# A change to a kernel

A Trainium2 kernel in Tile. Each change is traced through the code before it is run; then its result is given, and at the end why.

## The inputs

From the reference program:

~~~python
kernel_name = 'mk_conv_attn_hybrid_d2_conv_nchw384_2a8d00'
~~~

The reference program's inputs, by name, type and shape:

~~~text
x: float32 [8, 384, 32, 32]
L0_conv_qkv_w: float32 [384, 1152]
L0_conv_qkv_b: float32 [1152]
L0_conv_proj_w: float32 [384, 384]
L0_conv_proj_b: float32 [384]
L0_conv_mlp_w1: float32 [2, 192]
L0_conv_mlp_b1: float32 [192]
L0_conv_mlp_w2: float32 [192, 8]
L0_conv_mlp_b2: float32 [8]
L1_attn_qkv_w: float32 [1152, 384]
L1_attn_proj_w: float32 [384, 384]
L1_attn_proj_b: float32 [384]
L1_ffn_W1: float32 [1536, 384]
L1_ffn_b1: float32 [1536]
L1_ffn_W2: float32 [384, 1536]
L1_ffn_b2: float32 [384]
~~~

## The kernel

This version passes the check below. Parts that the changes do not touch are left out, as marked.

~~~python
from contextlib import ExitStack
import concourse.bass as bass
import concourse.tile as tile
from concourse import bass_isa, mybir
from concourse._compat import with_exitstack
from concourse.bass import ts
from concourse.masks import make_identity
F32 = mybir.dt.float32
F32R = mybir.dt.float32r
AF = mybir.ActivationFunctionType
ALU = mybir.AluOpType
AX = mybir.AxisListType
PSUM = bass.MemoryType.PSUM
DRAM = bass.MemoryType.DRAM
P = 128
QP = P // 2
B, C, IH, IW = 8, 384, 32, 32
N = IH * IW
KC = C // P
MT = N // P
HALF = 512
NH = N // HALF
H0, D0 = 8, 48
S0 = 64
NP0 = H0 // 2
NF0 = NP0 - 1
FR = D0 // NF0
HID = 192
HC = HID // 2
RW = 2 * IW - 1
NREL = RW * RW
QROWS = P // IW
GW = 2 * IH - QROWS
GROUPS = 32
H1, D1 = 6, 64
NP1 = H1 // 2
FF = 4 * C
FC = FF // P
# ... lines 39 to 42 left out
LAG = 2
class _Later:
    def __init__(self):
        self.due = []
    def after(self, steps, work):
        self.due.append([steps, work])
    def step(self):
# ... lines 50 to 66 left out
class _Shared:
    def __init__(self, tc, ctx):
# ... lines 69 to 73 left out
        self.ones = self.pool.tile([P, P], F32, tag="ones", name="ones")
        nc.gpsimd.memset(self.ones, 1.0)
    def mm2(self, name):
        return self.ps.tile([P, NH, HALF], F32, tag="p", name=name)
    def image(self, name):
        return self.pool.tile([P, KC, N], F32, tag="x", name=name)
    def weights(self, name):
        return self.pool.tile([P, KC * 3 * C], F32, tag="w", name=name)
class _Weights:
    def __init__(self, tc, ins, ready, shared):
        self.nc, self.ins, self.ready, self.shared = tc.nc, ins, ready, shared
    def load(self, here, mean):
        self.w = here.rearrange("p (k c) -> p k c", k=KC)
        self.mean = mean
        self.nc.scalar.dma_start(
            self.w, self.ins["L1_attn_qkv_wT"].rearrange("(k p) c -> p k c", p=P)
        )
# ... lines 91 to 95 left out
        for at in range(0, 3 * C, 2 * HALF):
# ... lines 97 to 106 left out
        for at, n, pm in self.sums:
# ... lines 108 to 121 left out
        self.nc, self.ready, self.x1, self.shared = tc.nc, ready, x1, shared
# ... lines 123 to 129 left out
def _layer0(tc, ins, x1, sums, shared, weights, beside):
# ... lines 131 to 133 left out
    kept = keep.enter_context(tc.tile_pool(name="a_kept", bufs=1, side="right"))
    with ExitStack() as ctx:
        const = ctx.enter_context(tc.tile_pool(name="a_const", bufs=1))
        qkp = ctx.enter_context(tc.tile_pool(name="a_qk", bufs=NP0))
        ep = ctx.enter_context(tc.tile_pool(name="a_e", bufs=9))
        small = ctx.enter_context(tc.tile_pool(name="a_small", bufs=2))
        dram = keep.enter_context(tc.tile_pool(name="a_dram", bufs=2, space=DRAM))
        mm2 = shared.mm2
        rsqrt = shared.rsqrt
        def etile(name, shape=(P, N)):
            return ep.tile(list(shape), F32, tag="e", name=name)
        def flat2(t):
            return t.rearrange("p h q -> p (h q)")
        later = _Later()
        over = kept.tile([P, 1], F32, tag="over", name="over")
        nc.gpsimd.memset(over, -1.0)
        SP = S0 - D0
        v = const.tile([P, MT, H0, S0], F32, tag="v", name="v")
        nc.gpsimd.memset(v, 1.0)
        def backwards(last, *dims):
            dims = [(1, n) if isinstance(n, int) else n for n in dims]
            return bass.AP(last.tensor, last.offset, [last.ap[0]] + [[-s, n] for s, n in dims])
# ... lines 156 to 162 left out
        b2 = const.tile([P, 1], F32, tag="b2", name="b2")
        nc.vector.memset(rel[:, QL:], 0.0)
        nc.vector.memset(w2, 0.0)
        nc.vector.memset(b2, 0.0)
        for r in range(2):
            src = ins["rel"]
            nc.scalar.dma_start(
                rel[r:P:QT, 0:QL], bass.AP(src.tensor, src.offset + r * NREL, [[QN, P // QT], [1, QL]])
            )
            src = ins["L0_conv_mlp_w1"]
            nc.scalar.dma_start(
                w1[r:P:QT], bass.AP(src.tensor, src.offset + r * HID, [[0, P // QT], [1, HID]])
            )
        def load_hidden_rest():
            with nc.allow_non_contiguous_dma(reason="a bias, once"):
                nc.scalar.dma_start(
                    w2[:, :, 0:H0], ins["L0_conv_mlp_w2"].rearrange("(k p) h -> p k h", p=HC)
                )
            for g in range(P // QT):
                nc.scalar.dma_start(b2[g * QT : g * QT + H0], ins["L0_conv_mlp_b2"].unsqueeze(1))
        table = dram.tile([H0, NREL], F32, tag="table", name="table", bufs=1)
        def load(b):
            t = shared.image(f"xn{b}")
            for k in range(KC):
                nc.sync.dma_start(t[:, k], x[b, ts(k, P)].rearrange("p h w -> p (h w)"))
            return t
        first = load(0)
        with nc.allow_non_contiguous_dma(reason="a bias, once"):
            nc.sync.dma_start(b1, ins["L0_conv_mlp_b1"].rearrange("(k p) -> p k", p=HC))
        grow = const.tile([P, H0, GW, IW], F32, tag="grow", name="grow")
        assert FR == S0 - D0
        both = shared.weights("w0")
        wqk = both[:, 0 : KC * 2 * C].rearrange(
            "p (k s h d) -> p k s h d", k=KC, s=2, d=S0
        )
        wv = both[:, KC * 2 * C :].rearrange("p (k c) -> p k c", k=KC)
        bqk = const.tile([P, 2, NF0], F32, tag="bqk", name="bqk")
        bv = const.tile([P, C], F32, tag="bv", name="bv")
        wp = kept.tile([P, NF0, C], F32, tag="wp", name="wp")
# ... lines 202 to 204 left out
        qkv_w, qkv_b = ins["L0_conv_qkv_w"], ins["L0_conv_qkv_b"]
        raw = grow.rearrange("p h w x -> p (h w x)")[:, 0 : KC * 2 * C].rearrange(
            "p (k s c) -> p k s c", k=KC, s=2
        )
        nc.sync.dma_start(
            raw.rearrange("p k s c -> p k (s c)"),
            qkv_w[:, 0 : 2 * C].rearrange("(k p) c -> p k c", p=P),
        )
        late = grow[:, H0 - 3 :].rearrange("p h w x -> p (h w x)")
        early = late[:, GW * IW : GW * IW + KC * 3 * C], late[:, 0 : 3 * C]
        def place_weights_qk():
            whole = 2 * NF0 * D0
            for s in range(2):
                nc.vector.tensor_copy(
                    wqk[:, :, s, :, 0:D0],
                    raw[:, :, s, 0:whole].rearrange("p k (h d) -> p k h d", d=D0),
                )
                for j in range(2):
                    at = whole + j * D0
                    nc.vector.tensor_copy(
                        wqk[:, :, s, j::2, D0:S0],
                        raw[:, :, s, at : at + D0].rearrange("p k (c d) -> p k c d", d=FR),
# ... lines 227 to 238 stand in the diff
                                    qkv_b.tensor, qkv_b.offset + s * C + at, [[1, n], [step, NF0]]
                                ),
                            )
        def load_weights_v_out():
            nc.scalar.dma_start(wv, qkv_w[:, 2 * C : 3 * C].rearrange("(k p) c -> p k c", p=P))
            nc.scalar.dma_start(bv, qkv_b[2 * C : 3 * C].partition_broadcast(P))
            pw = ins["L0_conv_proj_w"]
            for j in range(2):
                last = (2 * NF0 + j) * D0
                for row, n, at, step in (
                    (j * S0 + SP, D0, j * D0, 2 * D0),
                    (j * S0, FR, last, FR),
                ):
                    nc.scalar.dma_start(
                        wp[row : row + n],
                        bass.AP(
                            pw.tensor, pw.offset + at * C, [[C, n], [step * C, NF0], [1, C]]
                        ),
                    )
                nc.scalar.dma_start(wl[j * S0 + SP : (j + 1) * S0], pw[last : last + D0])
            with nc.allow_non_contiguous_dma(reason="a bias, once"):
# ... lines 260 to 270 stand in the diff
                            ph[0:HC, i], w1[g * QT : g * QT + 2, ts(k, HC)],
                            rel[g * QT : g * QT + 2, ts(r, HALF)], start=True, stop=True,
                        )
                    hid = etile(f"hid{r}{k}{a}", (HC, 2, HALF))
                    nc.scalar.activation(
                        hid.rearrange("p i q -> p (i q)"), ph[0:HC].rearrange("p i q -> p (i q)"),
                        AF.Gelu, bias=b1[:, k : k + 1],
                    )
                    hids[k, a] = hid
            return hids
        tiny = const.tile([P, 2], F32, tag="tiny", name="tiny")
# ... lines 282 to 287 stand in the diff
                        pb[ts(g, QT), 0], w2[:, k, :], hids[k, g // 2][:, g % 2],
# ... lines 289 to 295 stand in the diff
                nc.sync.dma_start(
                    table[:, NREL - at - n : NREL - at],
                    part[g * QT : g * QT + H0, HALF - n : HALF],
                )
        def grow_load(h, c, staged):
            run = (WR - 1) * RW + IW
            wide = oT[:, staged, 0 : WR * RW] if staged else etile(f"wide{h}_{c}", (P, WR * RW))
            for dy in range(QROWS):
                src = table[h : h + 1, :]
                at = src.offset + NREL - 1 - (WR * (c + 1) + QROWS - 2 - dy) * RW - 2 * (IW - 1)
                nc.sync.dma_start(
                    wide[ts(dy, IW), 0:run], bass.AP(src.tensor, at, [[1, IW], [1, run]])
                )
            return wide
        def grow_turn(h, c, wide):
            last = (WR - 1) * RW + IW - 1
            turned = backwards(wide[:, last : last + 1], (RW, WR), IW)
            if c % 2 == 0:
                nc.scalar.copy(grow[:, h, ts(c, WR), :], turned)
            else:
                nc.vector.tensor_copy(grow[:, h, ts(c, WR), :], turned)
        def group_norm(b, xn):
            stats = small.tile([P, KC, NH, 6], F32, tag="gst", name=f"gst{b}")
            there = dram.tile([C, NH * 6], F32, tag="there", name=f"there{b}")
            back = dram.tile([C, 2], F32, tag="back", name=f"back{b}")
            gs = small.tile([GROUPS, C // GROUPS * NH, 6], F32, tag="gs", name=f"gs{b}")
            mv = small.tile([GROUPS, 2], F32, tag="gmv", name=f"gmv{b}")
            of = small.tile([GROUPS, C // GROUPS, 2], F32, tag="gof", name=f"gof{b}")
            sc = small.tile([P, KC, 2], F32, tag="gsc", name=f"gsc{b}")
            def measure(k):
                for h in range(NH):
# ... lines 327 to 337 left out
            def scatter():
# ... lines 339 to 344 left out
                nc.gpsimd.tensor_copy(of, mv.unsqueeze(1).to_broadcast([GROUPS, C // GROUPS, 2]))
# ... lines 346 to 359 left out
        def project_qk(b, xn):
# ... lines 361 to 363 left out
            for pair in range(NF0):
                t = qk[pair]
                for s in range(2):
                    pq = mm2(f"pq{b}_{pair}_{s}")
                    for k in range(KC):
                        for h in range(NH):
# ... lines 370 to 377 left out
                    bias = bqk[:, s, pair : pair + 1]
                    if s == 0:
                        nc.vector.tensor_scalar(
                            t[:, s], flat2(pq), bias, D0**-0.5, ALU.add, ALU.mult
                        )
                    else:
                        nc.scalar.activation(t[:, s], flat2(pq), AF.Identity, bias=bias)
# ... lines 385 to 408 left out
        def scores(b, qk, u, weigh):
            pair, h, m2 = u
            s = [mm2(f"s{b}_{pair}_{h}_{m2}_{j}") for j in range(2)]
            for i in range(2):
                for c in range(2):
                    for j in range(2):
                        rows = slice(j * S0, j * S0 + D0)
# ... lines 416 to 434 left out
        def weigh(b, u, es):
            pair, h, m2 = u
            if m2 == 0:
                acc[b, pair] = mm2(f"o{b}_{pair}_{h}")
            po = acc[b, pair]
            for i in range(2):
                for r in range(2):
                    keys = ts(r, QP)
                    for j in range(2):
                        nc.tensor.matmul(
                            po[ts(j, S0), r], v[keys, 2 * m2 + i, 2 * pair + j, :],
                            es[j][keys, ts(i, HALF)], start=(m2 == 0 and i == 0),
                            stop=(m2 == MT // 2 - 1 and i == 1),
                        )
            if m2 < MT // 2 - 1:
                return None
            o = oT[:, pair, ts(h, HALF)]
            nc.scalar.copy(o, po[:, 0])
            def finish():
                nc.vector.tensor_add(o, po[:, 1], o)
                if h == NH - 1:
                    divide(b, pair)
            return finish
        def divide(b, pair):
            o = oT[:, pair]
            sd = dram.tile([2, N], F32, tag="sd", name=f"sd{b}_{pair}")
            rd = dram.tile([2, N], F32, tag="rd", name=f"rd{b}_{pair}")
            mine = sums[:, b, pair]
            inv = kept.tile([P, 2 * N // P], F32, tag="inv", name=f"inv{b}_{pair}", bufs=2)
            for j in range(2):
                nc.sync.dma_start(sd[j : j + 1], oT[j * S0 : j * S0 + 1, pair])
            with nc.allow_non_contiguous_dma(reason="sums"):
                nc.sync.dma_start(mine, sd.rearrange("j (p c) -> (j p) c", c=2 * N // P))
                nc.gpsimd.tensor_tensor(inv, mine, over.to_broadcast([P, 2 * N // P]), ALU.pow)
                nc.sync.dma_start(rd.rearrange("j (p c) -> (j p) c", c=2 * N // P), inv)
            rb = []
            def spread():
                rb.append(kept.tile([P, N], F32, tag="rb", name=f"rb{b}_{pair}"))
                for j in range(2):
                    nc.sync.dma_start(rb[0][ts(j, S0)], rd[j].partition_broadcast(S0))
                later.after(2, multiply)
            def multiply():
                nc.gpsimd.tensor_mul(o, o, rb[0])
                if b == B - 1:
                    if pair < NF0:
                        for j in range(2):
                            nc.gpsimd.memset(oT[j * S0 : j * S0 + SP, pair], 0.0)
                elif pair == NF0:
                    for c in range(NF0):
                        for j in range(2):
                            row = j * S0 + SP + c * FR
                            nc.sync.dma_start(
                                oT[j * S0 : j * S0 + SP, c], oT[row : row + FR, pair]
                            )
            later.after(2 if pair == NF0 else 3, spread)
        pps = {}
        def products(b, m, pairs):
            if (b, m) not in pps:
                pps[b, m] = mm2(f"pp{b}_{m}")
            for k in pairs:
                for h in range(NH):
                    nc.tensor.matmul(
                        pps[b, m][:, h], (wp[:, k] if k < NF0 else wl)[:, ts(m, P)],
                        oT[:, k, ts(h, HALF)],
                        start=(k == 0), stop=(k == (NF0 if b == B - 1 else NF0 - 1)),
                    )
        def residuals(b, temp):
            res = []
            for m in range(KC):
                res.append(temp(f"res{b}_{m}"))
                nc.sync.dma_start(res[m], x[b, ts(m, P)].rearrange("p h w -> p (h w)"))
            return res
        def project_out(b, res, pairs):
            for m in range(KC):
                products(b, m, pairs)
                nc.vector.scalar_tensor_tensor(
                    res[m], flat2(pps[b, m]), bp[:, m : m + 1], res[m], ALU.add, ALU.add
                )
                nc.sync.dma_start(x1[b][ts(m, P), :], res[m])
        units = [
            (pair, h, m2) for pair in range(NP0) for h in range(NH) for m2 in range(MT // 2)
        ]
        stages = group_norm(0, first)
        for stage in stages[:3]:
            stage()
        place_weights_qk()
        nc.scalar.activation(tiny[:, 1:2], tiny[:, 0:1], AF.Gelu)
# ... lines 522 to 534 stand in the diff
                for at, work in ((4, weights.subtract), (6, weights.heads)) for k in range(KC)
            ), (9, weights.store),
        ):
            later.after(at, work)
        parts = [(h, c) for h in range(H0) for c in range(4)]
        waiting = []
        def grow_loads(n, staged=None):
            for _ in range(n):
                part = parts.pop(0)
                waiting.append((*part, grow_load(*part, staged)))
        def grow_turns(n):
# ... lines 546 to 553 stand in the diff
        qk = project_qk(0, first)
        project_v(0, first)
        for b in range(B):
            held = []
            for i, u in enumerate(units):
                done = held.pop(0) if len(held) == LAG else None
                held.append(
                    (u, scores(b, qk, u, lambda: weigh(b, *done) if done else None))
                )
                if i == (8 if b == 0 else 1) and b + 1 < B:
                    xn = load(b + 1)
                    for at, stage in zip((5, 6, 7, 10, 13), group_norm(b + 1, xn)):
                        later.after(at, stage)
                if i == 3 and b > 0:
                    project_out(b - 1, residuals(b - 1, etile), range(NF0))
                if b == B - 1:
                    for at, work in beside:
                        if at == i:
                            work()
                later.step()
            if b + 1 < B:
                qk = project_qk(b + 1, xn)
            for done in held:
                finish = weigh(b, *done)
# ... lines 578 to 581 left out
        for m in range(KC):
            products(B - 1, m, range(NF0))
        later.finish()
    def load_rest(temp):
        rest.extend(residuals(B - 1, temp))
    def finish():
        project_out(B - 1, rest, range(NF0, NP0))
# ... lines 589 to 591 left out
def _range_check(tc, sums, flag, temp):
# ... lines 593 to 595 left out
    def over():
        good.append(temp("good"))
# ... lines 598 to 600 left out
    def worst():
        nc.vector.tensor_scalar(good[0], good[0], -1.0, 1.0, ALU.mult, ALU.add)
        bad.extend((temp("bad"), temp("worst")))
# ... lines 604 to 611 left out
def _layer0_shifted(tc, ins, x1):
    nc = tc.nc
    x = ins["x"]
    with ExitStack() as ctx:
        const = ctx.enter_context(tc.tile_pool(name="g_const", bufs=1))
# ... lines 617 to 622 left out
        wqk = const.tile([P, KC, 2, H0, S0], F32, tag="wqk", name="wqk")
# ... lines 624 to 632 left out
        for k in range(KC):
            for s in range(2):
                nc.sync.dma_start(
                    wqk[:, k, s, :, 0:D0],
                    qkv_w[ts(k, P), ts(s, C)].rearrange("p (h d) -> p h d", d=D0),
                )
        nc.sync.dma_start(wv, qkv_w[:, 2 * C : 3 * C].rearrange("(k p) c -> p k c", p=P))
        nc.sync.dma_start(bv, qkv_b[2 * C : 3 * C].partition_broadcast(P))
        for h in range(H0):
            rows = slice((h % 2) * S0, (h % 2) * S0 + D0)
            for s in range(2):
                at = s * C + h * D0
# ... lines 645 to 651 left out
        one = ctx.enter_context(tc.tile_pool(name="g_one", bufs=1))
        two = ctx.enter_context(tc.tile_pool(name="g_two", bufs=2))
        sp = ctx.enter_context(tc.tile_pool(name="g_s", bufs=4))
        small = ctx.enter_context(tc.tile_pool(name="g_small", bufs=4))
# ... lines 656 to 662 left out
        def load(b):
            t = xp.tile([P, KC, N], F32, tag="x", name="x")
            nc.sync.dma_start(t, x[bass.ds(b, 1)].rearrange("o (k p) h w -> p (o k) (h w)", p=P))
            return t
# ... lines 667 to 714 left out
        def project_qk(b, pair, xn):
            qk = two.tile([P, 2, N], F32, tag="qk", name=f"qk{pair}")
            for s in range(2):
                for h in range(NH):
# ... lines 719 to 726 left out
                    bias = bqk[:, s, pair : pair + 1]
# ... lines 728 to 734 left out
        def batch(b, xt):
# ... lines 736 to 738 left out
            oT = one.tile([P, NP0, N], F32, tag="oT", name=f"oT")
            qks, pts = {}, {}
            def scores(u):
# ... lines 742 to 747 left out
                rows = slice(j * S0, j * S0 + D0)
# ... lines 749 to 769 left out
            def weigh(u, e):
# ... lines 771 to 787 left out
                rows = slice(j * S0, (j + 1) * S0)
# ... lines 789 to 813 left out
def _relative_bias(tc, ins, grow):
    nc = tc.nc
    with ExitStack() as ctx:
        once = ctx.enter_context(tc.tile_pool(name="r_once", bufs=1))
        pool = ctx.enter_context(tc.tile_pool(name="r_pool", bufs=2))
        psum = ctx.enter_context(tc.tile_pool(name="r_psum", bufs=2, space=PSUM))
        dram = ctx.enter_context(tc.tile_pool(name="r_dram", bufs=1, space=DRAM))
# ... lines 821 to 824 left out
        b2 = once.tile([H0, 1], F32, tag="b2", name="b2")
# ... lines 826 to 832 left out
        for at in range(0, NREL, HALF):
            n = min(HALF, NREL - at)
            hid = pool.tile([HC, 2, HALF], F32, tag="hid", name=f"hid{at}")
            for k in range(2):
                ph = psum.tile([HC, HALF], F32, tag="ph", name=f"ph{at}_{k}")
# ... lines 838 to 841 left out
            pb = psum.tile([H0, HALF], F32, tag="pb", name=f"pb{at}")
# ... lines 843 to 862 left out
def _layer1(tc, ins, x1, out, shared, start, before=None, check=None):
    nc = tc.nc
    with ExitStack() as ctx:
        def pool(name, bufs):
            return ctx.enter_context(tc.tile_pool(name=name, bufs=bufs, reuse_waits="tile"))
# ... lines 868 to 871 left out
        small = pool("b_small", 2)
        dram = ctx.enter_context(tc.tile_pool(name="b_dram", bufs=2, space=DRAM))
        later = _Later()
        mm2 = shared.mm2
        rsqrt, ones = shared.rsqrt, shared.ones
        def wtile(name, shape=(P, N)):
            return work.tile(list(shape), F32, tag="w", name=name)
        def flat2(t):
            return t.rearrange("p h q -> p (h q)")
        def load(b):
            if b % 2 == 0:
                t = shared.image(f"bx{b}")
            else:
                t = xp.tile([P, KC, N], F32, tag="x", name=f"bx{b}")
            nc.sync.dma_start(t, x1[b].rearrange("(k p) n -> p k n", p=P))
            return t
# ... lines 888 to 903 left out
        b2 = per_partition("L1_ffn_b2")
# ... lines 905 to 943 left out
        def token_sums(name, xs, sqs):
            pst = mm2("ts" + name)
            for k in range(len(xs)):
                for i, s in enumerate((xs[k], sqs[k])):
                    for h in range(NH):
                        nc.tensor.matmul(
                            pst[ts(2 * i + h, 32), 0], ones[:, 0:32], s[:, ts(h, HALF)],
                            start=(k == 0), stop=(k == len(xs) - 1),
                        )
            rows = wtile("tr" + name, (P, HALF))
            nc.scalar.copy(rows, pst[:, 0])
            d = dram.tile([4, HALF], F32, tag="ts", name="td" + name)
            nc.sync.dma_start(d, rows[0:P:32])
            c = small.tile([P, 2, MT], F32, tag="tc", name="tc" + name)
            with nc.allow_non_contiguous_dma(reason="statistics"):
                nc.sync.dma_start(
                    c, bass.AP(d.tensor, d.offset, [[MT, P], [N, 2], [1, MT]])
                )
            return c
# ... lines 963 to 970 left out
        def project_qk(b, pair, s, xt, dst, sq, step=True, middle=None):
# ... lines 972 to 997 left out
        def head_sums(b, pair, sq, d):
            pst = mm2(f"hs{b}_{pair}")
# ... lines 1000 to 1005 left out
            rows = wtile(f"hr{b}_{pair}", (P, HALF))
# ... lines 1007 to 1039 left out
        def project_v(b, xt, m2, c=None, copy=nc.vector.tensor_copy):
# ... lines 1041 to 1058 left out
        def sign_weights(name, weights, chunks, size):
            raw = []
            mine = small.tile([P, NG], F32, tag="mine", name=f"mine{name}")
            mean = small.tile([P, NG], F32, tag="mean", name=f"mean{name}")
            def load():
                for g in range(NG):
                    raw.append(wtile(f"raw{name}{g}", (P, chunks, size)))
                    nc.sync.dma_start(
                        raw[g], ins[name].rearrange("(k p) c -> p k c", p=P)[:, :, ts(g, size)]
                    )
            def total(g):
                nc.vector.tensor_reduce(mine[:, g : g + 1], raw[g], AX.XY, ALU.add)
            def means():
                pm = mm2(f"gm{name}")
                nc.tensor.matmul(pm[:, 0, 0:NG], ones, mine, start=True, stop=True)
                nc.vector.tensor_scalar_mul(mean, pm[:, 0, 0:NG], -1.0 / (size * chunks * P))
            def sign(g):
                w = weights()
                nc.scalar.activation(
                    w[:, :, ts(g, size)], raw[g], AF.Sign, bias=mean[:, g : g + 1]
# ... lines 1079 to 1081 left out
            return load, total, means, sign
        acc, total, folded = {}, {}, {}
        def scores(b, qk, kc, u, weigh):
            pair, h, m2 = u
            s = [mm2(f"s{b}_{pair}_{h}_{m2}_{j}") for j in range(2)]
            for i in range(2):
                for c in range(2):
                    for j in range(2):
                        rows = ts(j, D1)
                        nc.tensor.matmul(
                            s[j][ts(c, QP), i],
                            qk[pair, 1][rows, ts(4 * m2 + 2 * i + c, QP)],
                            qk[pair, 0][rows, ts(h, HALF)], start=True, stop=True,
# ... lines 1095 to 1097 left out
            for j in range(2):
                e = wtile(f"e{b}_{pair}_{h}_{m2}_{j}")
# ... lines 1100 to 1104 left out
                es.append(e)
            if finish is not None:
                finish[0]()
            for j, e in enumerate(es):
                if m2 == 0:
                    total[j] = e
                elif m2 == 1:
                    t = wtile(f"t{b}_{pair}_{h}_{j}")
# ... lines 1113 to 1116 left out
                if m2 == MT // 2 - 1:
                    if h == 0:
                        folded[pair, j] = wtile(f"f{b}_{pair}_{j}")
                    t = total[j]
                    nc.vector.tensor_add(
                        folded[pair, j][:, ts(h, HALF)], t[:, 0:HALF], t[:, HALF:N]
# ... lines 1123 to 1126 left out
        def weigh(b, oT, u, es):
            pair, h, m2 = u
            if m2 == 0:
                acc[pair] = mm2(f"o{b}_{pair}_{h}")
            po = acc[pair]
            for i in range(2):
                for r in range(2):
                    keys = ts(r, QP)
                    for j in range(2):
                        at = pair * P + j * D1
                        nc.tensor.matmul(
                            po[ts(j, D1), r], v[keys, 2 * m2 + i, at : at + D1],
                            es[j][keys, ts(i, HALF)], start=(m2 == 0 and i == 0),
                            stop=(m2 == MT // 2 - 1 and i == 1),
                        )
            if m2 < MT // 2 - 1:
                return None
            o = oT[:, pair, ts(h, HALF)]
            return (
                lambda: nc.scalar.copy(o, po[:, 0]),
                lambda: nc.vector.tensor_add(o, po[:, 1], o),
            )
# ... lines 1149 to 1167 stand in the diff
                nc.sync.dma_start(sd, rows[0:P:32])
                nc.sync.dma_start(inv, spread(sd))
            def invert():
# ... lines 1171 to 1182 stand in the diff
            for h in range(NH):
                for j in range(2):
                    nc.tensor.matmul(
                        pst[ts(j, D1), h], ones[:, 0:D1], folded[pair, j][:, ts(h, HALF)],
                        start=True, stop=True,
                    )
            rb = room.tile([P, N], F32, tag="rb", name=f"rb{b}_{pair}")
            for h in range(NH):
                cols = ts(h, HALF)
                nc.vector.reciprocal(rb[:, cols], pst[:, h])
                nc.vector.tensor_mul(oT[:, pair, cols], oT[:, pair, cols], rb[:, cols])
        def project_out(b, oT, xt, then, between=None, parts=1):
            pps = []
            for pairs in (range(NP1 - 1), range(NP1 - 1, NP1)):
                if between is not None and NP1 - 1 in pairs:
                    between()
                for m in range(KC):
                    if len(pps) <= m:
                        pps.append(mm2(f"pp{b}_{m}"))
                    for h in range(NH):
                        for k in pairs:
                            nc.tensor.matmul(
                                pps[m][:, h], wp[:, k, ts(m, P)], oT[:, k, ts(h, HALF)],
                                start=(k == 0), stop=(k == NP1 - 1),
                            )
                    if NP1 - 1 in pairs:
                        for i in range(parts if m == KC - 1 else 1):
                            n = N // (parts if m == KC - 1 else 1)
                            cols = ts(i, n)
                            nc.vector.scalar_tensor_tensor(
                                xt[:, m, cols], flat2(pps[m])[:, cols], bp[:, m : m + 1],
# ... lines 1214 to 1216 left out
        def store(b, xt, k, cols=slice(0, N)):
# ... lines 1218 to 1220 left out
        def layer_norm(b, xt, c):
            high = wide.tile([P, KC, N], F32R, tag="o", name=f"un{b}")
            parts = []
            token_stats(f"f{b}", c)
            nc.gpsimd.tensor_mul(c[:, 0], c[:, 0], c[:, 1])
            r = dram.tile([2, N], F32, tag="lr", name=f"lr{b}")
            with nc.allow_non_contiguous_dma(reason="statistics"):
                nc.sync.dma_start(bass.AP(r.tensor, r.offset, [[MT, P], [N, 2], [1, MT]]), c)
            shift, scale = wtile(f"ls{b}"), wtile(f"lc{b}")
            nc.sync.dma_start(scale, r[1].partition_broadcast(P))
            nc.sync.dma_start(shift, r[0].partition_broadcast(P))
            un = [wtile(f"un{b}_{k}") for k in range(KC)]
            def scaled(k):
                nc.vector.tensor_mul(un[k], xt[:, k], scale)
            def shifted(k):
                nc.vector.tensor_sub(un[k], un[k], shift)
                nc.scalar.copy(high[:, k], un[k])
            def low(k):
                t = work.tile([P, N], F32R, tag="w", name=f"lun{b}_{k}")
                nc.vector.tensor_sub(t, un[k], high[:, k].bitcast(F32))
                parts.append((high[:, k], t))
# ... lines 1242 to 1250 left out
            return parts, begin, finish
        def largest(name, parts):
            mine = small.tile([P, 1], F32, tag="qm", name="qm" + name)
            nc.vector.tensor_reduce(mine, parts, AX.X, ALU.max)
            top = small.tile([P, 1], F32, tag="qt", name="qt" + name)
# ... lines 1256 to 1261 left out
        def evict(y, py, bias, parts, m, engine):
            if engine is nc.scalar:
                nc.scalar.activation(y, flat2(py), AF.Identity, bias=bias[:, m : m + 1])
            else:
                nc.vector.tensor_scalar_add(y, flat2(py), bias[:, m : m + 1])
            nc.vector.tensor_reduce(
                parts[:, m : m + 1], y, AX.X, ALU.max, apply_absolute_value=True
            )
        def feed_forward_1(b, un, between):
            y1, py = [], {}
            parts = small.tile([P, FC], F32, tag="parts1", name=f"parts1_{b}")
# ... lines 1273 to 1312 left out
        def feed_forward_2(b, supply, between, xt):
            py = [mm2(f"y2p{b}_{m}") for m in range(KC)]
            def products(k, m):
                for i in range(2):
                    for h in range(NH):
                        nc.tensor.matmul(
                            py[m][:, h], w2[:, k, ts(m, P)], supply.parts[k][i][:, ts(h, HALF)],
                            start=(k == 0 and i == 0), stop=(k == FC - 1 and i == 1),
                        )
            for k in range(FC):
# ... lines 1323 to 1328 left out
                later.step()
# ... lines 1330 to 1334 left out
            parts = small.tile([P, KC], F32, tag="parts2", name=f"parts2_{b}")
            for m in range(KC):
                evict(y2[:, m], py[m], b2, parts, m, nc.vector if m == 1 else nc.scalar)
            top = largest(f"2_{b}", parts)
# ... lines 1339 to 1346 left out
            for k in range(KC):
                later.after(k + 1, lambda k=k: add(k))
        def head_rows(b):
            return dram.tile([NP1, 8, HALF], F32, tag="hs", name=f"hd{b}")
        def attention_inputs(b, xt, rest=(), sums=None):
# ... lines 1352 to 1355 left out
            tk = token_sums(f"a{b}", *sums)
            def head(pair, *steps):
                head_sums(b, pair, sq, d)
                normalise_qk(b, pair, qk, d, kc, steps)
            for pair in range(NP1):
                for s in range(2):
                    project_qk(b, pair, s, xt, qk, sq)
                    if (pair, s) == (0, 1):
                        token_stats(f"a{b}", tk)
                    if s == 0 and pair > 0:
                        head(pair - 1, *((3, 3) if pair == 1 else (5, 4)))
            for work in rest:
                work()
                later.step()
            for m2 in range(MT // 2):
                project_v(b, xt, m2, tk)
            head(NP1 - 1, 4, 4)
            return qk, kc
        def kc_tile(b):
            return small.tile([P, NP1, 2, MT], F32, tag="kc", name=f"kc{b}")
        units = [
            (pair, h, m2) for pair in range(NP1) for h in range(NH) for m2 in range(MT // 2)
        ]
        xt = first
        for name, weights, shape, at, totals, means, signs in (
            ("L1_ffn_W1T", lambda: w1, (KC, FF // NG), 2, (5, 5, 5, 6, 6), 8, (9, 9, 9, 10, 10)),
            ("L1_ffn_W2T", lambda: w2, (FC, C // NG), 7, (10, 11, 12, 13, 14), 16, (17, 18, 19, 22, 23)),
        ):
            stages = sign_weights(name, weights, *shape)
            later.after(at, stages[0])
            later.after(means, stages[2])
            for g in range(NG):
                later.after(totals[g], lambda g=g, stages=stages: stages[1](g))
                later.after(signs[g], lambda g=g, stages=stages: stages[3](g))
        later.after(1, rest_of_pools)
        qk, kc = attention_inputs(0, xt)
        behind = None
        for b in range(B):
            assert B // NG == 1
            ffn, more = b < NG, b + 1 < B
            oT = None
            if b == 1 and check is not None:
                for i, stage in enumerate(check(wtile)):
                    later.after(2 * i + 5, stage)
            held = []
            for i, u in enumerate(units):
                done = held.pop(0) if len(held) == LAG else None
# ... lines 1403 to 1410 stand in the diff
                        behind()
                        behind = None
                    oT = wide.tile([P, KC, N], F32, tag="o", name=f"oT{b}")
                    ahead = load(b + 1) if more else None
                    if more:
                        *ahead_sums, stages = fold(f"a{b + 1}", ahead)
                        for at, stage in zip((13, 14, 15, 19, 20), stages):
                            later.after(at - i, stage)
            if not more:
                for done in held:
                    weigh_last(b, oT, done)
                later.finish()
                divide_last(b, oT, NP1 - 1)
                project_out(b, oT, xt, lambda m, cols: store(b, xt, m, cols), parts=NH)
                break
            if not ffn:
# ... lines 1427 to 1433 stand in the diff
                behind = lambda b=b, oT=oT, xt=xt: project_out(
                    b, oT, xt, lambda m, _: store(b, xt, m)
                )
            else:
                nqk, sq, d, nkc = {}, {}, head_rows(b + 1), kc_tile(b + 1)
                def project(pair, s, step=True, middle=None):
                    return project_qk(b + 1, pair, s, ahead, nqk, sq, step, middle)
                def normalise(pair, *steps):
                    normalise_qk(b + 1, pair, nqk, d, nkc, steps)
# ... lines 1443 to 1449 stand in the diff
                two = wtile(f"two{b}")
                nc.vector.tensor_add(two, xt[:, 0], xt[:, 1])
# ... lines 1452 to 1463 stand in the diff
                take()
                later.step()
                head_sums(b + 1, 0, sq, d)
                take = project(1, 1, step=False)
                normal()
                take()
                def between_1(m):
                    if m == 2:
                        normalise(0, 5, 2)
                    elif m == 4:
                        head_sums(b + 1, 1, sq, d)
                        normalise(1, 5, 3)
                y1, top = feed_forward_1(b, un, between_1)
                project(2, 0)
                quant_scale(top)
                supply = Supply(b, y1, top)
                supply.gelu(0)
                supply.gelu(1)
                supply.split(0)
                project(2, 1, step=False)()
                supply.split(1)
                supply.gelu(2)
                project_v(b + 1, ahead, MT // 2 - 1, copy=nc.scalar.copy)
                def between_2(k):
# ... lines 1488 to 1490 left out
                    elif k == 4:
                        token_stats(f"a{b + 1}", tk)
                    elif k > 4 and (k - 5) % 2 == 0:
                        scale_v(tk, (k - 5) // 2)
# ... lines 1495 to 1497 left out
def tile_conv_attn_hybrid(ctx: ExitStack, tc: tile.TileContext, ins, out):
    dram = ctx.enter_context(tc.tile_pool(name="x1", bufs=1, space=DRAM))
    x1 = dram.tile([B, C, N], F32, tag="x1", name="x1")
    ready = dram.tile([P, KC * 3 * C], F32, tag="ready", name="ready")
# ... lines 1502 to 1504 left out
    with ExitStack() as main, tc.manual_schedule():
        shared = _Shared(tc, main)
        start = _Start(tc, ready, x1, shared)
        before = _layer0(
            tc, ins, x1, sums, shared, _Weights(tc, ins, ready, shared),
            [(5, start.load_weights), (6, start.load_image)],
        )
        _layer1(
            tc, ins, x1, out, shared, start, before,
# ... lines 1514 to 1516 left out
    with tc.If(out_of_range > 0):
        _layer0_shifted(tc, ins, x1)
        with ExitStack() as again, tc.manual_schedule():
            shared = _Shared(tc, again)
            start = _Start(tc, ready, x1, shared)
            start.load_weights()
            start.load_image()
            _layer1(tc, ins, x1, out, shared, start)
# ... lines 1525 to 1557 left out
~~~

## The check

Each version is built for the chip and then run in the instruction-level simulator with its race detector on. The run must end, and the outputs must be finite and agree with the reference within bounds. A version can fail by a data race, a semaphore race, a deadlock, NaN or inf, wrong values, a read of memory that it has not written, or a refusal by the build. The simulator fills memory that was never written with NaN and refuses most reads of bytes that still belong to an earlier tile. Tile gives a tile its slot at its first write; tiles of one tag take their slots in the order in which the code first writes them, while other ready work may be reordered; a deadlock over slots is found when the kernel is built. The race detector takes semaphore waits and drains, with what follows from them, as order. Queue order serves between TensorE's matmuls and transposes, except in the row-tile case below; on another engine it does not order a compute instruction's write after an earlier compute instruction's read, whatever the distance. It also counts as data races, when nothing orders them, two engines on one PSUM bank and 32-partition quadrant, reads included; two matmuls from different row tiles of one tiling mode into one bank and quadrant; and two Pool instructions in which different Q7 cores both read or both write the same 16 partitions, the cores being counted from each operand's start partition. A wait on an engine's compute instruction covers its earlier compute instructions. Most reads of SBUF or PSUM bytes last written under another tensor's name are refused, padding included.

## Change 1, to the kernel above

~~~diff
--- before.py
+++ after.py
@@ -227,12 +227,12 @@
                     )
         def load_bias_qk():
             with nc.allow_non_contiguous_dma(reason="a bias, once"):
-                for j in range(2):
-                    for row, n, at, step in (
-                        (j * S0, D0, j * D0, 2 * D0),
-                        (j * S0 + D0, FR, (2 * NF0 + j) * D0, FR),
-                    ):
-                        for s in range(2):
+                for s in range(2):
+                    for j in range(2):
+                        for row, n, at, step in (
+                            (j * S0, D0, j * D0, 2 * D0),
+                            (j * S0 + D0, FR, (2 * NF0 + j) * D0, FR),
+                        ):
                             nc.scalar.dma_start(
                                 bqk[row : row + n, s],
                                 bass.AP(
@@ -260,11 +260,18 @@
                 nc.scalar.dma_start(bp, ins["L0_conv_proj_b"].rearrange("(k p) -> p k", p=P))
         oT = kept.tile([P, NP0, N], F32, tag="oT", name="oT")
         WR = GW // 4
+        def stir(bank, n):
+            for _ in range(n):
+                nc.tensor.matmul(
+                    bank.rearrange("p (a b) -> p a b", b=P), shared.ones,
+                    shared.ones.unsqueeze(1).to_broadcast([P, HALF // P, P]), start=True, stop=True,
+                )
         def hidden(r):
             hids = {}
             for k in range(2):
                 for a in range(2):
                     ph = mm2(f"ph{r}{k}{a}")
+                    stir(ph[:, 0], 1 if r or k or a else 7)
                     for i in range(2):
                         g = 2 * a + i
                         nc.tensor.matmul(
@@ -282,6 +289,7 @@
         nc.gpsimd.memset(tiny, 0.0)
         def table_part(r, hids):
             pb = mm2(f"pb{r}")
+            stir(pb[:, 1], 1)
             for k in range(2):
                 for g in range(P // QT):
                     nc.tensor.matmul(
@@ -289,7 +297,12 @@
                         start=(k == 0), stop=(k == 1),
                     )
             part = etile(f"part{r}", (P, HALF))
-            nc.vector.tensor_scalar_add(backwards(part[:, HALF - 1 : HALF], HALF), pb[:, 0], b2)
+            turned = backwards(part[:, HALF - 1 : HALF], HALF)
+            if r == 0:
+                nc.vector.tensor_scalar_add(turned, pb[:, 0], b2)
+            else:
+                stir(pb[:, 1], 2)
+                nc.scalar.activation(turned, pb[:, 0], AF.Identity, bias=b2)
             for g in range(P // QT):
                 at = g * QN + r * HALF
                 n = min(HALF, (QN if g < P // QT - 1 else QL) - r * HALF)
@@ -522,13 +535,13 @@
         load_hidden_rest()
         hids = [hidden(r) for r in range(2)]
         stages[3]()
-        weights.load(*early)
+        for r in range(2):
+            table_part(r, hids[r])
         load_bias_qk()
         nc.scalar.activation(tiny[:, 1:2], tiny[:, 0:1], AF.Exp)
+        weights.load(*early)
         load_weights_v_out()
         stages[4](nc.vector)
-        for r in range(2):
-            later.after(1, lambda r=r: table_part(r, hids[r]))
         for at, work in (
             (2, weights.add), (3, weights.means), (4, weights.take), *(
                 (at + k, lambda k=k, work=work: work(k))
@@ -546,8 +559,11 @@
             for _ in range(n):
                 grow_turn(*waiting.pop(0))
         for i, n in enumerate((3, 3, 3, 3, 2, 2, 2, 2)):
-            later.after(i + 3 + (i > 3), lambda n=n: grow_turns(n))
-            later.after(i + 1, lambda n=n: grow_loads(n))
+            later.after(i + 2 + (i > 3), lambda n=n: grow_turns(n))
+            if i == 0:
+                grow_loads(n)
+            else:
+                later.after(i, lambda n=n: grow_loads(n))
         for i in range(len(parts) - 20):
             later.after(i + 11, lambda: grow_turns(1))
             later.after(i + 8, lambda i=i: grow_loads(1, 1 + i % NF0))
@@ -1149,19 +1165,22 @@
         def weigh_last(b, oT, done):
             for finish in weigh(b, oT, *done) or ():
                 finish()
-        def divide(b, oT, pair, steps=(2, 2)):
-            pst = mm2(f"sum{b}_{pair}")
-            for h in range(NH):
-                for j in range(2):
-                    nc.tensor.matmul(
-                        pst[ts(2 * j + h, 32), 0], ones[:, 0:32], folded[pair, j][:, ts(h, HALF)],
-                        start=True, stop=True,
-                    )
-            rows = wtile(f"sr{b}_{pair}", (P, HALF))
-            nc.scalar.copy(rows, pst[:, 0])
-            sd = dram.tile([4, HALF], F32, tag="sd", name=f"sd{b}_{pair}")
-            rd = dram.tile([2, N], F32, tag="rd", name=f"rd{b}_{pair}")
-            inv = small.tile([P, 2 * N // P], F32, tag="inv", name=f"inv{b}_{pair}")
+        def divide(b, oT, pairs, steps=(2, 2)):
+            n = len(pairs)
+            name = f"{b}_{pairs[0]}"
+            pst = mm2(f"sum{name}")
+            for i, pair in enumerate(pairs):
+                for h in range(NH):
+                    for j in range(2):
+                        nc.tensor.matmul(
+                            pst[ts(2 * j + h, 32), i], ones[:, 0:32],
+                            folded[pair, j][:, ts(h, HALF)], start=True, stop=True,
+                        )
+            rows = wtile(f"sr{name}", (P, n * HALF))
+            nc.scalar.copy(rows, flat2(pst[:, 0:n]))
+            sd = dram.tile([4, n * HALF], F32, tag=f"sd{n}", name=f"sd{name}")
+            rd = dram.tile([4, n * HALF], F32, tag=f"rd{n}", name=f"rd{name}")
+            inv = small.tile([P, n * 2 * N // P], F32, tag=f"inv{n}", name=f"inv{name}")
             def spread(t):
                 return t.rearrange("a q -> (a q)").rearrange("(p c) -> p c", p=P)
             with nc.allow_non_contiguous_dma(reason="sums"):
@@ -1171,12 +1190,23 @@
                 nc.vector.reciprocal(inv, inv)
                 with nc.allow_non_contiguous_dma(reason="sums"):
                     nc.sync.dma_start(spread(rd), inv)
+                use(0)
+            def use(i):
+                pair = pairs[i]
                 rb = room.tile([P, N], F32, tag="rb", name=f"rb{b}_{pair}")
                 for j in range(2):
-                    nc.sync.dma_start(rb[ts(j, D1)], rd[j].partition_broadcast(D1))
-                later.after(
-                    steps[1], lambda: nc.vector.tensor_mul(oT[:, pair], oT[:, pair], rb)
-                )
+                    nc.sync.dma_start(
+                        rb[ts(j, D1)].rearrange("p (h q) -> p h q", h=NH),
+                        bass.AP(
+                            rd.tensor, rd.offset + (2 * j * n + i) * HALF,
+                            [[0, D1], [n * HALF, NH], [1, HALF]],
+                        ),
+                    )
+                def multiply():
+                    nc.vector.tensor_mul(oT[:, pair], oT[:, pair], rb)
+                    if i + 1 < n:
+                        use(i + 1)
+                later.after(steps[1], multiply)
             later.after(steps[0], invert)
         def divide_last(b, oT, pair):
             pst = mm2(f"sum{b}_{pair}")
@@ -1403,8 +1433,8 @@
                 held.append(
                     (u, scores(b, qk, kc, u, lambda: weigh(b, oT, *done) if done else None))
                 )
-                if done and done[0][1:] == (NH - 1, MT // 2 - 1):
-                    divide(b, oT, done[0][0])
+                if done and done[0] == (NP1 - 2, NH - 1, MT // 2 - 1):
+                    divide(b, oT, range(NP1 - 1))
                 later.step()
                 if i == 3:
                     if behind is not None:
@@ -1427,7 +1457,7 @@
                 def last(i, b=b, oT=oT, held=held):
                     weigh_last(b, oT, held[i])
                     if i == 1:
-                        divide(b, oT, NP1 - 1, (2, 4))
+                        divide(b, oT, [NP1 - 1], (2, 4))
                 nqk, nkc = attention_inputs(
                     b + 1, ahead, [lambda: last(0), lambda: last(1)], ahead_sums
                 )
@@ -1443,7 +1473,7 @@
                 for i in range(2):
                     project_v(b + 1, ahead, i)
                     weigh_last(b, oT, held[i])
-                divide(b, oT, NP1 - 1, (1, 1))
+                divide(b, oT, [NP1 - 1], (1, 1))
                 project_v(b + 1, ahead, 2)
                 fsq, fc = [], []
                 project_out(b, oT, xt, lambda m, _: fsq.append(square(f"f{b}", xt, m)), later.step)
@@ -1452,12 +1482,13 @@
                 nc.vector.tensor_add(fsq[0], fsq[0], fsq[1])
                 project(
                     0, 0,
-                    middle=lambda: fc.append(
-                        token_sums(f"f{b}", (xt[:, KC - 1], two), (fsq[KC - 1], fsq[0]))
-                    ),
-                )
+                    middle=lambda: fc.extend((
+                        token_sums(f"f{b}", (xt[:, KC - 1], two), (fsq[KC - 1], fsq[0])),
+                        token_sums(f"a{b + 1}", *ahead_sums),
+                    )),
+                )
+                tk = fc[1]
                 un, begin, normal = layer_norm(b, xt, fc[0])
-                tk = token_sums(f"a{b + 1}", *ahead_sums)
                 project(0, 1)
                 take = project(1, 0, step=False)
                 begin()
~~~

### Trace

**Step 1. Hunks in order.**
- `load_bias_qk`: the loop nest becomes `s`, `j`, `row`. Same DMAs into `bqk`.
- `stir`: new K=128 matmuls of `shared.ones`, into `ph[:, 0]` and `pb[:, 1]`.
- `table_part`: for `r == 1` the eviction moves to ScalarE with `AF.Identity` and `bias=b2`.
- `table_part` now runs at once, before `load_bias_qk`, and `weights.load(*early)` runs after it.
- `grow_loads` and `grow_turns` move one step earlier; the first batch loads at once.
- `divide` takes a list of pairs; new tags `sd1/sd2`, `rd1/rd2`, `inv1/inv2`; `use(i)` chains the pairs.
- Call sites: one call for pairs 0 and 1, and `[NP1 - 1]` elsewhere.
- `token_sums(f"a{b + 1}")` moves into `middle`.

**Step 2. Bias loop.** Rows, `n`, `at` and `step` depend on `j` only, and `s` picks the destination column and source offset. The eight DMAs are the same set with disjoint targets. Nothing else changes.

**Step 3. Shape and legality of `stir`.** `bank` is [128, 512], viewed as [128, 4, 128]. The moving operand is `ones` broadcast to [128, 4, 128], 512 fp32 columns, and the stationary operand is 128x128. Output is exactly one 2 KiB bank, and both operands are fp32. `ones` is written by `nc.gpsimd.memset(self.ones, 1.0)` before any use, under that tile.

**Step 4. Does the stir corrupt `ph`?** It fills `ph[:, 0]` on all 128 partitions with 128.0. The `i = 0` matmul follows with `start=True`, writing `ph[0:HC, 0]`, 96 partitions. The Trainium skill's PSUM page says a `first_mm` write clears the bits of the bank and the quadrants written, then overwrites. The Gelu reads `ph[0:HC]` only, so the leftover rows 96-127 are never read.

**Step 5. Is that write-after-write a row-tile race?** The stir uses all 128 rows; the hidden matmul uses the two rows at `g * QT`, a small row tile. The check counts different row tiles of one tiling mode in one bank and quadrant. A full-array stir and a small row tile are of different modes. The two small row tiles `i = 0` and `i = 1` still go to separate banks, and the stir touches bank 0 alone. Against the slot's earlier tile, the Gelu that read it must finish before the slot is given again, which orders the older row tiles too. This is the least comfortable place of the first half, but the printed rule does not catch it.

**Step 6. Stir on `pb`.** `stir(pb[:, 1], 1)` and, for `r == 1`, `stir(pb[:, 1], 2)` write bank 1. The evictions read `pb[:, 0]`, bank 0, so PE and ACT share no bank. Bank 1 of `pb` is never read.

**Step 7. The ACT eviction.** `turned` is [128, 512] with step -1 in SBUF; `pb[:, 0]` has all 128 partitions written by four column groups. `b2` is [P, 1] fp32, written by the memset and by `load_hidden_rest()`, which precedes. Identity with a pointer bias computes the same sum as the vector add. Operands are legal for ScalarE.

**Step 8. Slots of tag "e", 9 of them.** `hidden(0)` and `hidden(1)` make 8 tiles beside `rel`; `part0` is the tenth and takes the slot of `rel`, which `hidden(1)` reads last. `part1`, the eleventh, needs a slot of `hids[0]`; these are read last by `table_part(0)`'s matmuls, which need only `part0`'s predecessors. Then three `wide` tiles take the other three slots of `hids[0]`. No release depends on a later tile.

**Step 9. Growth schedule.** Loads fall now, then at 1..7; turns at 2,3,4,5,7,8,9,10. At step 2 the turn is registered before load 2, so batches 1 and 2 are outstanding, 6 tiles. At steps 6: batches 4, 5, 6 hold 2+2+2 = 6. The old spacing between load and turn is the same. All 20 are turned by step 10; staged turns start at 11, so `waiting.pop(0)` meets staged parts in order.
Does the first load read `table` too soon? The table DMAs are traced in `table_part` before it, on the same DRAM tile, so the read depends on them.

**Step 10. `weights.load` later.** `early` lies in `late`, from element 9600 on, while `raw` ends at 2304. The first 20 parts end at h = 4, that is 9600, so turns at steps 2-10 miss `early`; staged turns from 11 come after `weights.store` at 9. `weights.add` at 2 still follows the load. The body of `add` is left out.

**Step 11. `divide` with n = 2.** `pst[ts(2j+h, 32), i]`: bank i, quadrant 2j+h, each written once with `start=True`. `rows` is [128, 1024], a full `w` slot. `sd` is [4, 1024] = 4096 elements, `spread` gives [128, 32], and `inv` is `2*2*1024//128` = 32. With n = 1: 2048 elements, 16 columns, and `pst[:, 0:1]` reads only the written bank.
Read-back: `rd` row 2j+h, column `i*512+q`, is at `(2j+h)*n*512 + i*512 + q`. The AP has offset `(2*j*n+i)*HALF` and h step `n*HALF`: for j=1, h=1, i=1, 2560+1024 = 3584 = 3*1024+512, correct.

**Step 12. When do the multiplies run?** `done[0] == (1, 1, 3)` is unit 15, handed over at i = 17. The (1, 1) form, whose multiply must run by `project_out`'s `later.step`, fits counting the next step as one. So invert at 18, pair 0 at 20, `use(1)`, pair 1 at 22; the loop ends at 23. `project_out` reads `oT` pairs 0 and 1 after that, and the last batch has `later.finish()` first. `rb` for pair 1 is written after pair 0's multiply is issued, so one slot suffices.

**Step 13. Live `w` tiles.** `folded[0, j]` now lives from unit 3 until i = 17, so two more slots are held beside `folded[1, j]`. The pool's size and the other holders are left out, so the total cannot be formed. The release needs `pst` and unit 15's folds, and `rows` comes after the folded matmuls in code; `rows` does not gate the release. `inv2` adds about 256 bytes.

**Step 14. `token_sums` in `middle`.** `fc` gets f then a; `tk = fc[1]` is after `project`, as `layer_norm(b, xt, fc[0])` already needed the middle to have run. `ahead_sums` is filled by fold stages at 13-20. Tag `tc` has two slots, one for each, in the same order as before. The sums tiles are released earlier, before `layer_norm` takes `ls`, `lc` and `un`, which eases the `w` slots.

**Step 15. Weighing.** No index, bank or order printed fails. Residual risks are a slot shortage in tag "w" and the mixed tiling modes on `ph[:, 0]`. The riskiest new access is the stir before the row-tiled matmul; `start=True` with the full-array mode of `shared.ones` closes it. The forecast is that the version passes.

Verdict before the run: it passes the check (chance of passing: 82 in 100).

### Result

The version read memory that it had not written, or went out of bounds.

~~~text
RuntimeError: Attempt to read data for sbuf tensor grow_115 (id: 18) accessed memory that's partially uninitialized
~~~

## Trying a fix

The message names only `grow_115`, id 18; it gives no offset or instruction. `parts` starts with 8 * 4 = 32 entries. The added direct call `grow_loads(n)` at `i == 0` pops three of them before `range(len(parts) - 20)` is evaluated, so that range falls from 12 to 9. With the 20 batched parts, only 29 are loaded and turned: (7, 1), (7, 2) and (7, 3) stay behind. They are elements 13920 to 15359 of `grow`; the early weights fill up to 14975, so 14976 to 15359 are never written. The likely reader is the left-out part of `scores` for head 7. Twelve staged loads and turns must be registered whatever has been popped, so the count should come from `H0`, keeping the early load. No other printed count uses `parts`.

~~~diff
--- before.py
+++ after.py
@@ -565,5 +565,5 @@
             else:
                 later.after(i, lambda n=n: grow_loads(n))
-        for i in range(len(parts) - 20):
+        for i in range(H0 * 4 - 20):
             later.after(i + 11, lambda: grow_turns(1))
             later.after(i + 8, lambda i=i: grow_loads(1, 1 + i % NF0))
~~~

The range is 12 again, so all 32 parts are loaded and turned and `grow` is fully written. The staged steps, loads 8 to 19 and turns 11 to 22, are those of the passing kernel, and staged parts take no slot of tag "e". What remains is a fault hidden behind this one, in the stirring matmuls or in the chained multiplies of `divide`; their printed indices and order hold, so a pass is likely. Chance of passing: 85 in 100.

The patched version passed the check.

The run confirms that `grow` is now fully written before it is read and that nothing else in change 1 fails this check; it was not run on a chip. The patch cures the fault and gives up nothing: the early load stays, and no order is added. The reader in `scores` was a guess at left-out lines. The `parts` counted in `project_out` is another variable. No hunk was tested alone.

## Why change 1 failed

A trip count that is taken from a list is fixed when the expression is evaluated, and `range(len(parts) - 20)` is evaluated while the schedule is still being set up. Before the change every `grow_loads` was deferred through `later.after`, so nothing had been popped by then and the count was right.

Loads and turns both fell short by the same three parts, so no `waiting.pop(0)` met an empty list and nothing raised an error while the kernel was built. The weights held in `grow` count as written, under that tile's own name, so only the tail beyond them could show as uninitialized.

A chip would be harmed (not run): by the code, the part of head 7's bias for `c` = 1 to 3 would be weights and leftover bytes.

The trace in hindsight. Step 9 missed the fault by omission; the steps that it counted are right. It said "All 20 are turned by step 10; staged turns start at 11" and stopped without counting the loop that registers the staged turns. It took the remaining 12 parts as scheduled, although that loop stood as context in the very hunk that the step examined.

Step 10 used the layout of `grow` correctly but asked of the turns only whether they overwrite the weights too soon. It did not ask whether the turns cover all of `grow` afterwards. Step 15's "No index, bank or order printed fails" missed this trip count. The two risks that it named, slots of tag "w" and the mixed modes on `ph[:, 0]`, did not fail in the patched version.

To carry over. When a deferred call that consumes a list is made immediate, re-evaluate each later expression that takes the list's length while the schedule is being built, and total the work against the full buffer.
